# A change to a kernel

A Trainium2 kernel in Tile for eight cores. Each change is traced through the code before it is run; then its result is given, and at the end why.

## The inputs

From the reference program:

~~~python
kernel_name = 'mk_hybrid_d1_jaxref_r8_02353d'
~~~

The reference program's inputs, by name, type and shape, before any split over the cores:

~~~text
L0_attn_a_u: bfloat16 [16, 256, 128]
L0_attn_a_A_log: bfloat16 [64]
L0_attn_a_D: bfloat16 [128]
L0_attn_a_C_re: bfloat16 [128, 64]
L0_attn_a_C_im: bfloat16 [128, 64]
L0_attn_a_log_dt: bfloat16 [128]
L0_attn_b_W_attn: bfloat16 [768, 128]
L0_attn_b_W_proj: bfloat16 [128, 512]
L0_ffn_Wg: bfloat16 [128, 8]
L0_ffn_bg: bfloat16 [8]
L0_ffn_W1: bfloat16 [8, 128, 256]
L0_ffn_b1: bfloat16 [8, 256]
L0_ffn_W2: bfloat16 [8, 256, 128]
L0_ffn_b2: bfloat16 [8, 128]
~~~

## The kernel

This version passes the check below.

~~~python
import math
import ml_dtypes
import numpy as np
import concourse.bass as bass
import concourse.tile as tile
from concourse import mybir
BF = mybir.dt.bfloat16
F32 = mybir.dt.float32
U32 = mybir.dt.uint32
I32 = mybir.dt.int32
PEAK = 38.0
ACT = mybir.ActivationFunctionType
ALU = mybir.AluOpType
AX = mybir.AxisListType
PE = mybir.EngineType.PE
ENG = mybir.EngineType
bf16 = ml_dtypes.bfloat16
def input_shard_spec():
    return {"L0_attn_a_u": (("core_a", "core_b", "hbm"), None, None)}
def _tables():
    k = np.arange(256)[:, None].astype(np.float64)
    l = np.arange(256)[None, :].astype(np.float64)
    ang = (2 * k + 1) * (2 * l + 1) * np.pi / 1024
    sym = np.stack([np.cos(ang), np.sin(ang)], 0)
    cs = sym.transpose(1, 0, 2).reshape(128, 2, 2, 256)
    th = (2 * k + 1) * l * np.pi / 512
    fk = np.stack([np.cos(th), np.sin(th)], 0) / 256.0
    fk = fk.reshape(2, 128, 2, 256).transpose(3, 0, 2, 1)
    fk = fk.reshape(32, 8, 4, 128).transpose(0, 2, 1, 3).reshape(32, 8 * 512)
    fk = np.tile(fk[None], (4, 1, 1)).reshape(128, 8 * 512)
    p = np.arange(128)
    bm = (p[:, None] // 32 == np.arange(4)[None, :]).astype(np.float64)
    io8 = np.broadcast_to(np.arange(8.0)[None], (128, 8))
    hm = ((p[:, None] // 8) % 8 == np.arange(8)[None, :]).astype(np.float64)
    h16 = (p[:, None] // 8 == np.arange(16)[None, :]).astype(np.float64)
    low = (p[:, None] % 32 < 16).astype(np.float64)
    f32 = np.concatenate([bm, io8, hm, h16, low, 1 - low], 1).astype(np.float32)
    ident = np.eye(128)
    q = np.arange(64)
    triq = np.where(q[None, :] >= (p[:, None] % 64), 0.0, -30000.0)
    blk = (p[:, None] // 8 == p[None, :] // 8).astype(np.float64)
    low = (p % 32 < 16).astype(np.float64)
    px = (p[:, None] == p[None, :] + 16) * low[None, :]
    py = (p[:, None] == p[None, :] - 16) * (1 - low)[None, :]
    bfc = np.concatenate([ident, triq, px, py, blk], 1).astype(bf16)
    return cs.reshape(128, 1024).astype(bf16), fk.astype(bf16), f32, bfc
def kernel(tc: tile.TileContext, ins: dict, outs: list) -> None:
    nc = tc.nc
    out = outs[0]
    x_in = ins["L0_attn_a_u"]
    cs_np, fk_np, f32_np, bfc_np = _tables()
    cs_d = nc.inline_tensor(cs_np, name="cs_tab")
    fk_d = nc.inline_tensor(fk_np, name="fk_tab")
    f32_d = nc.inline_tensor(f32_np, name="f32_tab")
    bfc_d = nc.inline_tensor(bfc_np, name="bfc_tab")
    with tc.sbuf_pool(name="const", bufs=1) as cp, tc.sbuf_pool(name="work", bufs=1) as wp:
        alog = cp.tile([128, 1], BF, name="alog")
        for h, q in enumerate((nc.scalar, nc.gpsimd)):
            q.dma_start(alog[64 * h:64 * h + 64, :], ins["L0_attn_a_A_log"][:].unsqueeze(1))
        ldt = cp.tile([128, 128], BF, name="ldt")
        nc.sync.dma_start(ldt[:], ins["L0_attn_a_log_dt"][:].partition_broadcast(128))
        nc.scalar.preload_act_table_set("natural_log_exp_and_others")
        xx = cp.tile([128, 2, 2, 128], BF, name="xx")
        nc.sync.dma_start(xx[:].rearrange("p b c m -> p b (c m)"), x_in.rearrange("b (p c) m -> p b (c m)", c=2))
        x = [xx[:, b] for b in range(2)]
        cdup = cp.tile([128, 2, 64], BF, name="cdup")
        nc.scalar.dma_start(cdup[:], ins["L0_attn_a_C_re"][:, :].unsqueeze(1).to_broadcast([128, 2, 64]))
        bfc = cp.tile([128, 576], BF, name="bfc")
        nc.sync.dma_start(bfc[:], bfc_d[:, :])
        ident = bfc[:, 0:128]
        mz = bfc[:, 128:192]
        perm = (bfc[:, 192:320], bfc[:, 320:448])
        blk = bfc[:, 448:576]
        cs = cp.tile([128, 2, 2, 256], BF, name="cs")
        nc.scalar.dma_start(cs[:], cs_d[:, :].rearrange("p (l c k) -> p l c k", l=2, c=2))
        fk = cp.tile([128, 4, 8, 128], BF, name="fk")
        fkv = fk_d[:, :].rearrange("p (c b k) -> p c b k", b=8, c=4)
        nc.sync.dma_start(fk[:, 2:4], fkv[:, 2:4])
        f32c = cp.tile([128, 38], F32, name="f32c")
        nc.scalar.dma_start(f32c[:], f32_d[:, :])
        bm = f32c[:, 0:4]
        io8 = f32c[:, 4:12]
        hm = f32c[:, 12:20]
        h16 = f32c[:, 20:36]
        nc.sync.dma_start(fk[:, 0:2], fkv[:, 0:2])
        dbc = cp.tile([128, 128], BF, name="dbc")
        nc.sync.dma_start(dbc[:], ins["L0_attn_a_D"][:].partition_broadcast(128))
        wa = cp.tile([128, 6, 128], BF, name="wa")
        nc.sync.dma_start(wa[:], ins["L0_attn_b_W_attn"].rearrange("(s o) c -> o s c", o=128))
        wpr = cp.tile([128, 4, 128], BF, name="wpr")
        nc.sync.dma_start(wpr[:], ins["L0_attn_b_W_proj"].rearrange("c (s k) -> c s k", s=4))
        wgr = cp.tile([128, 8], BF, name="wgr")
        nc.sync.dma_start(wgr[:], ins["L0_ffn_Wg"][:, :])
        wgb = cp.tile([128, 8], BF, name="wgb")
        nc.sync.dma_start(wgb[:], ins["L0_ffn_Wg"][127, :].partition_broadcast(128))
        wg = cp.tile([128, 2, 8], BF, name="wg")
        nc.gpsimd.memset(wg[:, 1, :], 0.0)
        nc.sync.dma_start(wg[127:128, 0, :], ins["L0_ffn_bg"][:].unsqueeze(0))
        w1r = cp.tile([128, 8, 256], BF, name="w1r")
        nc.sync.dma_start(w1r[0:127], ins["L0_ffn_W1"][:, 0:127, :].rearrange("e d h -> d e h"))
        w1l = cp.tile([128, 8, 256], BF, name="w1l")
        nc.sync.dma_start(w1l[:], ins["L0_ffn_W1"][:, 127, :].partition_broadcast(128))
        w1 = cp.tile([128, 8, 256], BF, name="w1")
        nc.sync.dma_start(w1[127:128], ins["L0_ffn_b1"][:, :].unsqueeze(0))
        w2 = cp.tile([128, 16, 128], BF, name="w2")
        nc.sync.dma_start(w2[:], ins["L0_ffn_W2"].rearrange("e (c p) d -> p (e c) d", p=128))
        b2 = cp.tile([8, 128], BF, name="b2")
        nc.sync.dma_start(b2[:], ins["L0_ffn_b2"][:, :])
        jv = wp.tile([128, 40], F32, name="jv")
        nc.gpsimd.iota(jv[:, 0:32], [[-8, 32]], base=0, channel_multiplier=0, allow_small_or_imprecise_dtypes=True)
        nc.gpsimd.iota(jv[:, 32:40], [[-1, 8]], base=0, channel_multiplier=0, allow_small_or_imprecise_dtypes=True)
        eps = wp.tile([128, 1], F32, name="eps")
        nc.vector.memset(eps[:], 1e-5)
        warm = wp.tile([128, 512], BF, name="warm")
        nc.vector.memset(warm[:], 0.0)
        kd = wp.tile([128, 8, 4, 32], BF, name="kd")
        nc.vector.memset(kd[:, :, :, 16:32], 0.0)
        vmt = [wp.tile([128, 2, 544], BF, name="vm%d" % b) for b in range(2)]
        vzt = [wp.tile([128, 2, 544], BF, name="vz%d" % b) for b in range(2)]
        vm = [t_[:, :, 0:512].rearrange("p t (j x) -> p t j x", j=4) for t_ in vmt]
        vz = [t_[:, :, 0:512].rearrange("p t (j x) -> p t j x", j=4) for t_ in vzt]
        xnc = {n: wp.tile([128, 2, 128], BF, name=n + "xn") for n in ("m1a", "m1b", "m2a", "m2b")}
        def ln_bn(src, pfx):
            st = wp.tile([128, 2, 6], F32, name=pfx + "st")
            for t in range(2):
                nc.vector.bn_stats(st[:, t, :], src[:, t, :])
            return st
        def ln_aggr(st, pfx):
            mv = wp.tile([128, 2, 2], F32, name=pfx + "mv")
            for t in range(2):
                nc.vector.bn_aggr(mv[:, t, :], st[:, t, :])
            return mv
        def ln_stats(src, pfx):
            return ln_aggr(ln_bn(src, pfx), pfx)
        def ln_rstd(mv, pfx):
            rs = wp.tile([128, 2], F32, name=pfx + "rs")
            nc.scalar.activation(rs[:], mv[:, :, 1], ACT.Ln, bias=eps[:])
            nc.scalar.activation(rs[:], rs[:], ACT.Exp, scale=-0.5)
            return rs
        mhalf = wp.tile([128, 2], F32, name="mhalf")
        nc.vector.memset(mhalf[:], -0.5)
        def pool_rstd(mv, pfx):
            rs = wp.tile([128, 2], F32, name=pfx + "rs")
            nc.gpsimd.tensor_scalar(rs[:], mv[:, :, 1], 1e-5, None, ALU.add)
            nc.gpsimd.tensor_tensor(rs[:], rs[:], mhalf[:], ALU.pow)
            return rs
        def ln_apply(eng, src, dst, mv, rs, m=128):
            for t in range(2):
                r = eng.tensor_scalar(dst[:, t, 0:m], src[:, t, 0:m], mv[:, t, 0:1], rs[:, t:t + 1],
                                  ALU.subtract, ALU.mult)
            return r
        def layernorm(src, dst, pfx, m=128):
            mv = ln_stats(src, pfx)
            ln_apply(nc.vector, src, dst, mv, ln_rstd(mv, pfx), m)
        k1 = wp.tile([128, 4, 128], BF, name="k1")
        x1 = [wp.tile([128, 2, 128], F32, name="x1_%d" % b) for b in range(2)]
        wpz = wp.tile([128, 2, 4, 128], BF, name="wpz")
        wat = wp.tile([128, 6, 128], BF, name="wat")
        wpt = wp.tile([128, 4, 128], BF, name="wpt")
        with tc.psum_pool(name="ps_k", bufs=1) as pk, tc.manual_schedule(engines={PE, ENG.DVE, ENG.Activation, ENG.Pool}):
            kf = pk.tile([128, 4, 128], F32, name="kf")
            def heat(n):
                for _ in range(n):
                    nc.tensor.matmul(kf[:].rearrange("p a b -> p (a b)"), lhsT=warm[:, 0:128], rhs=warm[:],
                                     start=True, stop=True)
            heat(8)
            nega = wp.tile([128, 1], F32, name="nega")
            dtg = wp.tile([128, 16, 4], F32, name="dtg")
            for h in range(2):
                ps = slice(64 * h, 64 * h + 64)
                nc.scalar.activation(dtg[ps], ldt[ps, :].rearrange("p (mi g) -> p g mi", mi=4)[:, 16 * h:16 * h + 16, :],
                                     ACT.Exp)
            nc.scalar.activation(nega[:], alog[:], ACT.Exp)
            ar1 = wp.tile([128, 64, 32], F32, name="ar1")
            ar2 = wp.tile([128, 64, 8], F32, name="ar2")
            dtf = dtg[:].rearrange("p g m -> p (g m)").unsqueeze(2)
            e1 = wp.tile([128, 16, 128], BF, name="e1")
            e2 = wp.tile([128, 64, 8], BF, name="e2")
            e2c = wp.tile([128, 16, 4, 8], BF, name="e2c")
            u = wp.tile([128, 2, 2, 128], BF, name="u")
            def ar1_part(eng, q):
                s = slice(16 * q, 16 * q + 16)
                eng.tensor_tensor(ar1[:, s, :], dtf[:, s].to_broadcast([128, 16, 32]),
                                  jv[:, 0:32].unsqueeze(1).to_broadcast([128, 16, 32]), ALU.mult)
            def e1_part(q):
                nc.scalar.activation(e1[:].rearrange("p g x -> p (g x)")[:, 512 * q:512 * q + 512],
                                     ar1[:, 16 * q:16 * q + 16, :].rearrange("p s a -> p (s a)"), ACT.Exp, scale=nega[:])
            ar1_part(nc.vector, 0)
            nc.gpsimd.tensor_tensor(ar2[:], dtf.to_broadcast([128, 64, 8]),
                                    jv[:, 32:40].unsqueeze(1).to_broadcast([128, 64, 8]), ALU.mult)
            ar1_part(nc.gpsimd, 2)
            ar1_part(nc.gpsimd, 3)
            e1_part(0)
            ar1_part(nc.vector, 1)
            e1_part(1)
            nc.scalar.activation(e2[:], ar2[:], ACT.Exp, scale=nega[:])
            e1_part(2)
            e1_part(3)
            ct0 = pk.tile([128, 128], BF, name="tpw")
            nc.tensor.transpose(ct0[:], cdup[:].rearrange("p h n -> p (h n)"), ident)
            heat(8)
            cts = wp.tile([128, 16, 4], BF, name="cts")
            for h in range(2):
                ps = slice(64 * h, 64 * h + 64)
                nc.vector.tensor_copy(cts[ps], ct0[ps, :].rearrange("p (mi g) -> p g mi", mi=4)[:, 16 * h:16 * h + 16, :])
            mvs = [ln_stats(x[b], "l%d" % b) for b in range(2)]
            nc.vector.tensor_tensor(e2c[:].rearrange("p g m b -> p (g m) b"), e2[:],
                                    cts[:].rearrange("p g m -> p (g m)").unsqueeze(2).to_broadcast([128, 64, 8]), ALU.mult)
            rss = [pool_rstd(mvs[b], "l%d" % b) for b in range(2)]
            ln_apply(nc.vector, x[0], u[:, 0], mvs[0], rss[0])
            for tl in xnc.values():
                nc.gpsimd.memset(tl[:, :, 127:128], 1.0)
            for b in range(2):
                for tl in (vmt[b], vzt[b]):
                    nc.gpsimd.memset(tl[:], 0.0)
            ub = wp.tile([128, 2, 4, 128], BF, name="ub")
            def fwd(b):
                up = pk.tile([128, 4, 128], F32, name="up%d" % b)
                for c in range(4):
                    for lc in range(2):
                        nc.tensor.matmul(up[:, c], lhsT=cs[:, lc, c // 2, (c % 2)::2],
                                         rhs=u[:, b, lc, :], start=(lc == 0), stop=(lc == 1))
                nc.scalar.copy(ub[:, b], up[:])
            for h in range(2):
                ps = slice(64 * h, 64 * h + 64)
                kp = pk.tile([128, 16, 4, 8], F32, name="kp", bufs=2)
                for g in range(16):
                    nc.tensor.matmul(kp[:, g].rearrange("p m b -> p (m b)"), lhsT=e1[ps, g, :],
                                     rhs=e2c[ps, g].rearrange("p m b -> p (m b)"), start=True, stop=True)
                if h == 0:
                    nc.vector.tensor_tensor(kd[:, :, :, 0:16].rearrange("p b m g -> p g m b"), kp[:],
                                            bm.unsqueeze(1).unsqueeze(3).to_broadcast([128, 16, 4, 8]), ALU.mult)
                else:
                    for m in range(4):
                        ps = slice(32 * m, 32 * m + 32)
                        nc.scalar.copy(kd[ps, :, m, 16:32].rearrange("p b g -> p g b"), kp[ps, :, m, :])
            fwd(0)
            ln_apply(nc.vector, x[1], u[:, 1], mvs[1], rss[1])
            wgd = wp.tile([128, 8], F32, name="wgd")
            pa = [wp.tile([128, 4, 128], BF, name="pa%d" % b) for b in range(2)]
            pb = [wp.tile([128, 4, 128], BF, name="pb%d" % b) for b in range(2)]
            yy = [wp.tile([128, 4, 128], BF, name="yy%d" % b) for b in range(2)]
            dbw = wp.tile([128, 128], F32, name="dbw")
            nc.vector.tensor_scalar(dbw[:], dbc[:], 1.0 / 256, None, ALU.mult)
            kfc = [pk.tile([128, 128], F32, name="kp", bufs=2) for _ in range(2)]
            for c in (2, 3, 0, 1):
                dst = kf[:, c, :] if c > 1 else kfc[c][:]
                for b in range(8):
                    nc.tensor.matmul(dst, lhsT=fk[:, c, b, :], rhs=kd[:, b].rearrange("p m g -> p (m g)"),
                                     start=(b == 0), stop=(b == 7))
                if c == 3:
                    nc.scalar.copy(k1[:, 2:4, :], kf[:, 2:4, :])
                    fwd(1)
                    b = 0
                    nc.vector.tensor_tensor(pa[b][:, 2:4], ub[:, b, 2:4], k1[:, 2:4], ALU.mult)
                    nc.vector.tensor_tensor(pb[b][:, 0:2], ub[:, b, 0:2], k1[:, 2:4], ALU.mult)
                if c < 2:
                    nc.vector.tensor_tensor(k1[:, c, :], kfc[c][:], dbw[:], ALU.add)
            wps = pk.tile([128, 4, 128], F32, name="up0")
            wpv = wps[:].rearrange("p a b -> p (a b)").bitcast(BF)
            wps2 = pk.tile([128, 4, 128], BF, name="tpw")
            for s in range(6):
                nc.tensor.transpose(wpv[:, 128 * s:128 * s + 128], wa[:, s, :], ident)
            for s in range(4):
                nc.tensor.transpose(wps2[:, s, :], wpr[:, s, :], ident)
            heat(2)
            nc.scalar.copy(wat[:], wpv[:, 0:768].rearrange("p (s c) -> p s c", s=6))
            nc.scalar.copy(wpt[:], wps2[:])
            yps = []
            for b in range(2):
                yp = pk.tile([128, 2, 128], F32, name="yp%d" % b)
                yps.append(yp)
                nc.vector.tensor_tensor(pa[b][:, 0:2], ub[:, b, 0:2], k1[:, 0:2], ALU.mult)
                if b == 0:
                    nc.vector.tensor_tensor(yy[b][:, 0:2], pa[b][:, 0:2], pa[b][:, 2:4], ALU.subtract)
                nc.vector.tensor_tensor(pb[b][:, 2:4], ub[:, b, 2:4], k1[:, 0:2], ALU.mult)
                if b == 0:
                    nc.vector.tensor_tensor(yy[b][:, 2:4], pb[b][:, 0:2], pb[b][:, 2:4], ALU.add)
                if b:
                    heat(3)
                    nc.vector.tensor_tensor(pa[b][:, 2:4], ub[:, b, 2:4], k1[:, 2:4], ALU.mult)
                    nc.vector.tensor_tensor(x1[0][:], x[0], yps[0][:], ALU.add)
                    mva = ln_stats(x1[0], "m1a")
                    nc.vector.tensor_tensor(pb[b][:, 0:2], ub[:, b, 0:2], k1[:, 2:4], ALU.mult)
                    nc.vector.tensor_tensor(yy[b][:, 0:2], pa[b][:, 0:2], pa[b][:, 2:4], ALU.subtract)
                    nc.vector.tensor_tensor(yy[b][:, 2:4], pb[b][:, 0:2], pb[b][:, 2:4], ALU.add)
                for lc in range(2):
                    for c in range(4):
                        nc.tensor.matmul(yp[:, lc], lhsT=cs[:, c % 2, c // 2, lc::2], rhs=yy[b][:, c],
                                         start=(c == 0), stop=(c == 3))
            nc.gpsimd.tensor_tensor(wgd[0:127], wgr[0:127], wgb[0:127], ALU.subtract)
            nc.gpsimd.tensor_copy(wg[0:127, 0, :], wgd[0:127])
            nc.gpsimd.tensor_tensor(wg[0:127, 1, :], wgd[0:127], wg[0:127, 0, :], ALU.subtract)
            for e in range(0, 8, 2):
                nc.gpsimd.tensor_tensor(w1[0:127, e:e + 2], w1r[0:127, e:e + 2], w1l[0:127, e:e + 2], ALU.subtract)
            for i in range(2):
                nc.gpsimd.tensor_scalar(wpz[:, i], wpt[:], f32c[:, 36 + i:37 + i], None, ALU.mult)
            for b in range(2):
                for tl in (vmt[b][:, 0], vmt[b][:, 1]):
                    for lo in (16, 256):
                        nc.gpsimd.memset(tl[:, lo:lo + 272].rearrange("p (j y) -> p j y", j=2)[:, :, 0:128].rearrange(
                            "p j (c e) -> p j c e", c=4)[:, :, :, 0:8], 1.0)
                for z in range(2):
                    for lo in (16, 256):
                        nc.gpsimd.memset(vzt[b][64 * z:64 * z + 64, z, lo:lo + 272].rearrange("p (j y) -> p j y", j=2)
                                         [:, :, 0:128].rearrange("p j (c e) -> p j c e", c=4)[:, :, :, 0:8], 1.0)
            nc.vector.tensor_tensor(x1[1][:], x[1], yps[1][:], ALU.add)
        every = [wp.tile([128, 8, 256], BF, name="every%d" % b) for b in range(2)]
        mine = [wp.tile([128, 2, 128], BF, name="mine%d" % b) for b in range(2)]
        x2 = [wp.tile([128, 2, 128], F32, name="x2_%d" % b) for b in range(2)]
        x3 = [wp.tile([128, 2, 128], F32, name="x3_%d" % b) for b in range(2)]
        scale = 1.0 / math.sqrt(8.0)
        with tc.psum_pool(name="ps", bufs=1, reuse_waits="tile") as pp, tc.manual_schedule(engines={PE}):
            def bank(name, shape=(128, 512), dt=F32, tag="a"):
                return pp.tile(list(shape), dt, tag=tag, name=name, bufs=2 if tag == "a" else 1)
            def big(name, shape):
                return pp.tile(list(shape), F32, tag="st", name=name, bufs=2)
            def heat2(n):
                hb = big("heat", (128, 2, 512))
                for i in range(n):
                    nc.tensor.matmul(hb[:, i % 2], lhsT=warm[:, 0:128], rhs=warm[:], start=True, stop=True)
            def after(inst, prev):
                tc.add_manual_dep(inst.ins, prev.ins.name, mybir.DependencyInfo(
                    mybir.DependencyClass.NoSync, mybir.DependencyReason.DATA), reason="order")
            applied = {}
            tail = []
            def ln_transpose(src, pfx, bg, xn=None, mv=None, split=False, hot=0):
                m = 128 if xn is None else 127
                if xn is None:
                    xn = wp.tile([128, 2, 128], BF, name=pfx + "xn")
                mv = mv or ln_stats(src, pfx)
                rs = pool_rstd(mv, pfx) if bg or pfx == "at0" else ln_rstd(mv, pfx)
                if hot:
                    heat2(hot)
                if split:
                    yield
                if bg:
                    yield
                applied[pfx] = ln_apply(nc.vector, src, xn, mv, rs, m)
                if bg:
                    yield
                xt = wp.tile([128, 256], BF, name=pfx + "xt")
                tp = bank(pfx + "tp", (128, 2, 128), BF)
                for t in range(2):
                    nc.tensor.transpose(tp[:, t, :], xn[:, t, :], ident)
                if pfx in ("m1a", "m2b"):
                    heat2(2)
                dst = xt[:].rearrange("p (m t) -> p t m", t=2)
                if bg or pfx == "at0":
                    applied[pfx + "xt"] = nc.vector.tensor_copy(dst, tp[:])
                else:
                    nc.scalar.copy(dst, tp[:])
                yield
                return xt
            def moe(xs, xo, pfx, bg, alt=False):
                xt = yield from ln_transpose(xs, pfx, bg, xnc[pfx], mva if pfx == "m1a" else None,
                                            hot=4 if pfx == "m2b" else 0)
                hs, ts, ys = {}, {}, {}
                split = pfx == "m2b"
                sm = bank(pfx + "sm", (128, 2, 8), tag="a" if bg or alt else "v1")
                for t in range(2):
                    for c in range(2):
                        nc.tensor.matmul(sm[:, t, :], lhsT=xt[:, t::2], rhs=wg[:, c, :], start=(c == 0), stop=(c == 1))
                def hidden(g, half=None):
                    if half is None:
                        hp = big(pfx + "hp", (128, 2, 2, 256))
                        h = wp.tile([128, 2, 2, 256], BF, name="h", bufs=4)
                        for i in range(2):
                            for c in range(2):
                                nc.tensor.matmul(hp[:, i, c], lhsT=w1[:, 2 * g + i, c * 128:c * 128 + 128], rhs=xt[:],
                                                 start=True, stop=True)
                        if (pfx, g) == ("m1a", 0):
                            nc.scalar.activation(h[:, 0], hp[:, 0], ACT.Relu)
                            nc.vector.tensor_scalar(h[:, 1], hp[:, 1], 0.0, None, ALU.max)
                        elif alt:
                            for i in range(2):
                                nc.scalar.activation(h[:, i], hp[:, i], ACT.Relu)
                        else:
                            nc.scalar.activation(h[:], hp[:], ACT.Relu)
                        hs[g] = h
                        return
                    if not half:
                        hs[g] = wp.tile([128, 2, 2, 256], BF, name="h", bufs=4)
                    hp = bank(pfx + "hp", (128, 2, 256))
                    for c in range(2):
                        nc.tensor.matmul(hp[:, c], lhsT=w1[:, 2 * g + half, c * 128:c * 128 + 128], rhs=xt[:],
                                         start=True, stop=True)
                    if (bg and not tail) or (half and not bg):
                        nc.vector.tensor_scalar(hs[g][:, half], hp[:], 0.0, None, ALU.max)
                    else:
                        nc.scalar.activation(hs[g][:, half], hp[:], ACT.Relu)
                def scale_act(g):
                    tm = wp.tile([128, 4, 128], BF, name="tm", bufs=6)
                    y = ys.pop(g)
                    for i in range(2):
                        for t in range(2):
                            nc.scalar.activation(tm[:, 2 * i + t], y[:, i, t], ACT.Copy, scale=comb[:, 2 * g + i, t:t + 1])
                    ts[g] = tm
                def outp(g):
                    tag = "v%d" % (g - 2) if alt and g > 1 else "v1" if not alt and not bg and g == 3 else "a"
                    y = bank(pfx + "y", (128, 2, 2, 128), tag=tag)
                    h = hs.pop(g)
                    for i in range(2):
                        for t in range(2):
                            for c in range(2):
                                nc.tensor.matmul(y[:, i, t, :], lhsT=h[:, i, c, t::2],
                                                 rhs=w2[:, 4 * g + 2 * i + c, :], start=(c == 0), stop=(c == 1))
                    ys[g] = y
                def scale_y(g):
                    tm = wp.tile([128, 4, 128], BF, name="tm", bufs=6)
                    r = nc.vector.tensor_tensor(tm[:], ys.pop(g)[:].rearrange("p i t m -> p (i t) m"),
                                            comb[:, 2 * g:2 * g + 2, :].rearrange("p e t -> p (e t)").unsqueeze(2)
                                            .to_broadcast([128, 4, 128]), ALU.mult)
                    if bg and scaled:
                        after(r, scaled[0])
                    ts[g] = tm
                if split:
                    hidden(0, 0)
                    hidden(0, 1)
                m8 = wp.tile([128, 2, 8], F32, name=pfx + "m8")
                ix = wp.tile([128, 2, 8], U32, name=pfx + "ix")
                for t in range(2):
                    nc.vector.max(m8[:, t, :], sm[:, t, :])
                ed = wp.tile([128, 2], F32, name=pfx + "ed")
                nc.vector.tensor_tensor(ed[:], m8[:, :, 1], m8[:, :, 0], ALU.subtract)
                if not bg:
                    nc.scalar.activation(ed[:], ed[:], ACT.Exp)
                for t in range(2):
                    nc.vector.max_index(ix[:, t, :], m8[:, t, :], sm[:, t, :])
                ixf = wp.tile([128, 2, 2], F32, name=pfx + "ixf")
                nc.vector.tensor_copy(ixf[:], ix[:, :, 0:2])
                oh = wp.tile([128, 2, 2, 8], F32, name=pfx + "oh")
                nc.vector.tensor_tensor(oh[:].rearrange("p t i e -> p (t i) e"),
                                        io8.unsqueeze(1).to_broadcast([128, 4, 8]),
                                        ixf[:].rearrange("p t i -> p (t i)").unsqueeze(2).to_broadcast([128, 4, 8]),
                                        ALU.is_equal)
                if bg:
                    hidden(0, 0)
                    yield
                    hidden(0, 1)
                    yield
                    nc.scalar.activation(ed[:], ed[:], ACT.Exp)
                    hidden(1, 0)
                elif not split:
                    hidden(0)
                    yield
                    hidden(1)
                    yield
                else:
                    yield
                    hidden(1)
                    yield
                if alt:
                    hidden(2)
                    outp(0)
                    yield
                sp = wp.tile([128, 2], F32, name=pfx + "sp")
                nc.vector.tensor_scalar(sp[:], ed[:], 1.0, None, ALU.add)
                w01 = wp.tile([128, 2], F32, name=pfx + "w01")
                nc.vector.reciprocal(w01[:], sp[:])
                tw = wp.tile([128, 2, 8], F32, name=pfx + "tw")
                for t in range(2):
                    r = nc.vector.scalar_tensor_tensor(tw[:, t], oh[:, t, 1], ed[:, t:t + 1], oh[:, t, 0], ALU.mult, ALU.add)
                    if alt:
                        after(r, applied["at0xt"])
                comb = wp.tile([128, 8, 2], F32, name=pfx + "comb")
                nc.vector.tensor_tensor(comb[:].rearrange("p e t -> p t e"), tw[:],
                                        w01[:].unsqueeze(2).to_broadcast([128, 2, 8]), ALU.mult)
                cbb = wp.tile([128, 2, 8], BF, name=pfx + "cbb")
                nc.vector.tensor_copy(cbb[:], comb[:].rearrange("p e t -> p t e"))
                def comb_t():
                    ctp = bank(pfx + "ctp", (8, 2, 128), BF, tag="a" if bg or alt else "v1")
                    for t in range(2):
                        nc.tensor.transpose(ctp[:, t, :], cbb[:, t, :], ident)
                    cbt = wp.tile([8, 2, 128], BF, name=pfx + "cbt")
                    nc.vector.tensor_copy(cbt[:], ctp[:])
                    return cbt
                def acc_b2():
                    for t in range(2):
                        nc.tensor.matmul(acc[:, t], lhsT=cbt[:, t, :], rhs=b2[:], start=(t == 0), stop=False,
                                         skip_group_check=True)
                def pair(k, a, b):
                    if (a, b) == (0, 1):
                        r = wp.tile([128, 4, 128], BF, name="tm", bufs=6)
                        nc.gpsimd.tensor_tensor(r[:], ts[a][:], ts[b][:], ALU.add)
                        ts[k] = r
                def acc_g(g):
                    for i in range(2):
                        nc.tensor.matmul(acc[:].rearrange("p t m -> p (t m)"), lhsT=ident,
                                         rhs=ts[g][:, 2 * i:2 * i + 2].rearrange("p t m -> p (t m)"),
                                         start=False, stop=(g == 3 and i == 1), skip_group_check=True)
                if bg:
                    for g in range(3):
                        yield
                        outp(g)
                        scale_y(g)
                        if g == 1:
                            pair(0, 0, 1)
                        yield
                        hidden(g + 1, 1)
                        if g < 2:
                            yield
                            hidden(g + 2, 0)
                    cbt = comb_t()
                    yield
                    outp(3)
                    scale_y(3)
                    pair(2, 2, 3)
                    yield
                else:
                    if not alt:
                        hidden(2)
                        outp(0)
                    scale_y(0)
                    if not alt:
                        yield
                    hidden(3)
                    yield
                    cbt = comb_t()
                    outp(1)
                    scale_y(1)
                    if not alt:
                        outp(2)
                    yield
                    if alt:
                        outp(2)
                        scale_y(2)
                        pair(0, 0, 1)
                        yield
                        outp(3)
                        scale_y(3)
                        yield
                    acc = bank(pfx + "acc", (128, 2, 128), tag="a" if alt else "v0")
                    if not alt:
                        scale_act(2)
                        outp(3)
                        scale_y(3)
                    acc_b2()
                    acc_g(0)
                    yield
                    if not alt:
                        acc_g(1)
                    acc_g(2)
                    yield
                    acc_g(3)
                if bg:
                    acc = bank(pfx + "acc", (128, 2, 128))
                    acc_b2()
                    for g in (0, 2, 3):
                        acc_g(g)
                    yield
                r = nc.vector.tensor_tensor(xo[:], xs[:], acc[:], ALU.add)
                if bg:
                    after(r, applied["m2b"])
                yield
            xta = {}
            kbs = {}
            qt = {}
            kt = {}
            ctm = {}
            prepped = {}
            def diag(ap):
                return ap.rearrange("p (j y) -> p j y", j=4)[:, :, 0:128].rearrange(
                    "p j (c e) -> p j c e", c=4)[:, :, :, 0:8]
            def prep(b, bg):
                pfx = "at%d" % b
                xt = yield from ln_transpose(x2[b], pfx, bg, split=not bg)
                xta[b] = xt
                xz = wp.tile([128, 2, 64], BF, name="xz%d" % b)
                nc.gpsimd.tensor_copy(xz[:], xt[:].rearrange("p (c h m) -> p c h m", c=2, h=2)[:, :, 0, :])
                qt[b] = wp.tile([128, 4, 256], BF, name="qt%d" % b)
                kt[b] = wp.tile([128, 8, 256], BF, name="kt%d" % b)
                kb = kbs[b] = wp.tile([128, 256], BF, name="kb%d" % b)
                kp = bank("kps", (128, 256), tag="a" if bg else "v0")
                nc.tensor.matmul(kp[:], lhsT=wat[:, 4, :], rhs=xt[:], start=True, stop=True)
                def q_mm(sp):
                    qp = bank("qps", (128, 2, 256))
                    for s in range(2):
                        nc.tensor.matmul(qp[:, s], lhsT=wat[:, 2 * sp + s, :], rhs=xt[:], start=True, stop=True)
                    return qp
                if bg:
                    nc.vector.tensor_copy(kb[:], kp[:])
                    nc.vector.tensor_copy(qt[b][:, 0:2], q_mm(0)[:])
                    for i in (0, 4):
                        nc.vector.tensor_scalar(kt[b][:, i, :], kb[:], hm[:, i:i + 1], None, ALU.mult)
                    yield
                    nc.vector.tensor_copy(qt[b][:, 2:4], q_mm(1)[:])
                    yield
                else:
                    qps = [q_mm(sp) for sp in range(2)]
                    nc.scalar.copy(qt[b][:, 0:2], qps[0][:])
                    for i in (0, 4):
                        nc.vector.tensor_scalar(kt[b][:, i, :], kp[:], hm[:, i:i + 1], None, ALU.mult)
                    nc.scalar.copy(kb[:], kp[:])
                    yield
                    nc.vector.tensor_copy(qt[b][:, 2:4], qps[1][:])
                for i in (1, 5):
                    nc.vector.tensor_scalar(kt[b][:, i, :], kb[:], hm[:, i:i + 1], None, ALU.mult)
                yield
                vp = bank("vps", (128, 3, 128))
                for t in range(2):
                    nc.tensor.matmul(vp[:, t, :], lhsT=xt[:, 128 * t:128 * t + 128], rhs=wat[:, 5, :], start=True, stop=True)
                nc.tensor.matmul(vp[:, 2, :], lhsT=xz[:].rearrange("p c m -> p (c m)"), rhs=wat[:, 5, :], start=True, stop=True)
                def heads(ap):
                    return ap.rearrange("p (c j d) -> p j c d", c=4, j=4)
                for t in range(2):
                    nc.vector.tensor_copy(diag(vmt[b][:, t]), heads(vp[:, t]))
                for z in range(2):
                    ps = slice(64 * z, 64 * z + 64)
                    prepped[b] = nc.vector.tensor_copy(diag(vzt[b][ps, z]), heads(vp[ps, 2]))
                for i in (2, 6, 3, 7):
                    nc.gpsimd.tensor_tensor(kt[b][:, i, :], kb[:], hm[:, i:i + 1].to_broadcast([128, 256]), ALU.mult)
                ctm[b] = wp.tile([128, 2, 4, 256], BF, name="ctm%d" % b)
                yield
            mx = wp.tile([128, 2, 2], F32, name="mx")
            def guard(b):
                r = nc.vector.tensor_reduce(mx[:, b, 0:1], qt[b][:], AX.XY, ALU.max, apply_absolute_value=True)
                after(r, prepped[1])
                yield
                r = nc.vector.tensor_reduce(mx[:, b, 1:2], kbs[b][:], AX.X, ALU.max, apply_absolute_value=True)
                after(r, prepped[1])
                yield
            flag = wp.tile([1, 1], I32, name="flag")
            def verdict():
                bd = wp.tile([128, 2], BF, name="bd")
                nc.vector.tensor_tensor(bd[:], mx[:, :, 0], mx[:, :, 1], ALU.mult)
                yield
                bt = bank("bt", (1, 2, 128))
                for b in range(2):
                    nc.tensor.matmul(bt[:, b], lhsT=bd[:, b:b + 1], rhs=blk, start=True, stop=True)
                pk_ = wp.tile([1, 1], F32, name="pk_")
                nc.vector.tensor_reduce(pk_[:], bt[:].rearrange("p b n -> p (b n)"), AX.X, ALU.max)
                nc.vector.tensor_scalar(pk_[:], pk_[:], PEAK / scale, None, ALU.is_le)
                nc.vector.tensor_copy(flag[:], pk_[:])
                yield
            def exact_attention(pending):
                vt = [wp.tile([128, 2, 128], BF, name="vt%d" % b) for b in range(2)]
                ob = [wp.tile([128, 2, 512], BF, name="ob%d" % b) for b in range(2)]
                for b in range(2):
                    vp = bank("sv", (128, 2, 128))
                    for t in range(2):
                        nc.tensor.matmul(vp[:, t], lhsT=xta[b][:, 128 * t:128 * t + 128], rhs=wat[:, 5, :],
                                         start=True, stop=True)
                    nc.vector.tensor_copy(vt[b][:], vp[:])
                with tc.For_i(0, 16, 1) as h:
                    for b in range(2):
                        km = wp.tile([128, 256], BF, name="km", bufs=2)
                        nc.vector.tensor_scalar(km[:], kbs[b][:], h16[:, bass.ds(h, 1)], None, ALU.mult)
                        with tc.For_i(0, 4, 1) as g:
                            for t in range(2):
                                sp_ = bank("ss", (128, 256))
                                nc.tensor.matmul(sp_[:], lhsT=qt[b][:, bass.ds(g, 1), t::2].rearrange("p a q -> p (a q)"),
                                                 rhs=km[:], start=True, stop=True)
                                sm = wp.tile([128, 256], F32, name="ssm", bufs=2)
                                nc.vector.tensor_copy(sm[:], sp_[:])
                                nc.gpsimd.affine_select(sm[:], sm[:], [[-1, 256]], ALU.is_ge, -3.0e38, base=t,
                                                        channel_multiplier=2)
                                nm = wp.tile([128, 4], F32, name="snm", bufs=2)
                                nc.vector.tensor_reduce(nm[:, 0:1], sm[:], AX.X, ALU.max)
                                nc.vector.tensor_scalar(nm[:, 1:2], nm[:, 0:1], -scale, None, ALU.mult)
                                pe_ = wp.tile([128, 256], BF, name="spe", bufs=2)
                                nc.scalar.activation(pe_[:], sm[:], ACT.Exp, scale=scale, bias=nm[:, 1:2],
                                                     accum_out=nm[:, 2:3])
                                nc.vector.reciprocal(nm[:, 3:4], nm[:, 2:3])
                                tp = bank("stp", (128, 2, 128), BF)
                                for i in range(2):
                                    nc.tensor.transpose(tp[:, i], pe_[:, 128 * i:128 * i + 128], ident)
                                ptt = wp.tile([128, 2, 128], BF, name="sptt", bufs=2)
                                nc.vector.tensor_copy(ptt[:], tp[:])
                                po = bank("spo", (128, 8))
                                for i in range(2):
                                    nc.tensor.matmul(po[:], lhsT=ptt[:, i], rhs=vt[b][:, i, bass.ds(h * 8, 8)],
                                                     start=(i == 0), stop=(i == 1))
                                nc.vector.tensor_scalar(ob[b][:, t, bass.ds(g * 128 + h * 8, 8)], po[:], nm[:, 3:4], None,
                                                        ALU.mult)
                with tc.For_i(0, 4, 1) as g:
                    for b in range(2):
                        for t in range(2):
                            tp = bank("sot", (128, 128), BF)
                            nc.tensor.transpose(tp[:], ob[b][:, t, bass.ds(g * 128, 128)], ident)
                            ot = wp.tile([128, 128], BF, name="sot_", bufs=2)
                            nc.vector.tensor_copy(ot[:], tp[:])
                            pj = bank("spj", (128, 128))
                            nc.tensor.matmul(pj[:], lhsT=ot[:], rhs=wpt[:, bass.ds(g, 1), :].rearrange("p a c -> p (a c)"),
                                             start=True, stop=True)
                            nc.vector.tensor_tensor((x3, x2)[b][b][:, t], (x3, x2)[b][b][:, t], pj[:], ALU.add)
                nc.vector.memset(ctm[0][:], 0.0)
                nc.vector.memset(qt[1][:], 0.0)
                for t in range(2):
                    nc.vector.memset(diag(vmt[1][:, t]), 0.0)
                    nc.vector.memset(diag(vzt[1][:, t]), 0.0)
                for pt in pending:
                    nc.gpsimd.memset(pt[:], 1.0)
            oacc = {}
            def scores(b, sp, j, pi):
                q2 = qt[b][:, 2 * sp:2 * sp + 2, :]
                if True:
                    cr = [(ci, slice(64 * ci, 64 * ci + 64), dict(skip_group_check=True, tile_position=(64 * ci, 0)))
                          for ci in range(2)]
                    if j < 4:
                        st = big("st", (128, 2, 2, 256))
                        for ci, r, kw in cr:
                            nc.tensor.matmul(st[:, ci, :, 64:256], lhsT=kt[b][r, 4 * pi + j, 0:128],
                                             rhs=q2[r, :, 64:256], start=True, stop=True, **kw)
                        for ci, r, kw in cr:
                            nc.tensor.matmul(st[:, ci, :, 0:64], lhsT=kt[b][r, 4 * pi + j, 128:256],
                                             rhs=q2[r, :, 192:256], start=True, stop=True, **kw)
                        pt = wp.tile([128, 2, 2, 256], BF, name="pt", bufs=10)
                    else:
                        st = big("stz", (128, 2, 4, 2, 64))
                        for z in range(2):
                            for ci, r, kw in cr:
                                nc.tensor.matmul(st[64 * z:64 * z + 64, ci], lhsT=ident[r, r],
                                                 rhs=mz[r].unsqueeze(1).to_broadcast([64, 8, 64]), start=True, stop=False,
                                                 skip_group_check=True, tile_position=(64 * ci, 64 * z))
                        for jj in range(4):
                            for z in range(2):
                                for ci, r, kw in cr:
                                    nc.tensor.matmul(st[64 * z:64 * z + 64, ci, jj],
                                                     lhsT=kt[b][r, 4 * pi + jj, 128 * z:128 * z + 64],
                                                     rhs=q2[r, :, 128 * z:128 * z + 64], start=False, stop=(jj == 3),
                                                     skip_group_check=True, tile_position=(64 * ci, 64 * z))
                        pt = wp.tile([128, 2, 4, 2, 64], BF, name="pt", bufs=10)
                    sl = "p a b c -> p (a b c)" if j < 4 else "p a b c d -> p (a b c d)"
                    nc.scalar.activation(pt[:].rearrange(sl), st[:].rearrange(sl), ACT.Exp, scale=scale)
                    if j < 4:
                        pm = pt[:, :, :, 0:128].rearrange("p c s (h q) -> p (c s) h q", h=2)
                        nc.gpsimd.affine_select(pm, pm, [[0, 4], [0, 2], [1, 64]], ALU.is_ge, 0.0, base=64,
                                                channel_multiplier=-1)
                    return pt
            late = []
            def pvs(b, sp, j, pts):
                if j == 0:
                    oacc[b, sp] = [pp.tile([128, 2, 256], F32, name="v%d" % t) for t in range(2)]
                bk = oacc[b, sp]
                def mm(i, kk, c, q, rhs, start, stop):
                    o = slice(32 * c, 32 * c + 32)
                    nc.tensor.matmul(bk[i][o, :, q], lhsT=kk[:, o], rhs=rhs, start=start, stop=stop,
                                     skip_group_check=True, tile_position=(0, 32 * c))
                if j < 4:
                    for c in range(4):
                        mm(j // 2, vm[b][:, 0, j], c, slice(64, 256), pts[c % 2][:, c // 2, :, 64:256], j == 0, False)
                    for c in range(4):
                        mm(j // 2, vm[b][:, 1, j], c, slice(192, 256), pts[c % 2][:, c // 2, :, 0:64], False, j == 3)
                else:
                    for jj in range(4):
                        for z in range(2):
                            for c in range(4):
                                mm(jj // 2, vz[b][:, z, jj], c, slice(128 * z, 128 * z + 64), pts[c % 2][:, c // 2, jj],
                                   jj == 2 and z == 0, jj == 1 and z == 1)
                if j in (4, 3):
                    i = int(j == 3)
                    if i == 0:
                        late[:] = [wp.tile([128, 2, 256], BF, name="ob", bufs=4) for _ in range(2)]
                    ob = list(late)
                    end = (b, sp, i) == (1, 1, 1)
                    parts = ((0, 1), (1, 2)) if sp == 1 else ((0, 2),)
                    for lo, up in parts if end else ((0, 2),):
                        nc.vector.tensor_copy(ob[i][:, lo:up], bk[i][:, lo:up])
                    if i:
                        fin.append((b, sp, ob, parts))
                    if end:
                        tail.append(1)
                        run(bg2, 1)
                        finish()
            fin = []
            scaled = {}
            def finish():
                while fin:
                    b, sp, ob, parts = fin.pop()
                    if True:
                        sums = bank("sums", (128, 2, 256), tag="v0" if (b, sp) == (1, 1) else "a")
                        rc = wp.tile([128, 2, 256], F32, name="rc", bufs=2)
                        rb = wp.tile([128, 2, 256], BF, name="rb", bufs=2)
                        for k, lo, up in ((0, 0, 2),) + tuple((1,) + p for p in parts):
                            nc.tensor.matmul(sums[:, lo:up].rearrange("p s q -> p (s q)"), lhsT=perm[k],
                                             rhs=ob[k][:, lo:up].rearrange("p s q -> p (s q)"), start=(k == 0),
                                             stop=(k == 1), skip_group_check=True)
                        for lo, up in parts:
                            nc.scalar.activation(rc[:, lo:up], sums[:, lo:up], ACT.Ln)
                            nc.scalar.activation(rb[:, lo:up], rc[:, lo:up], ACT.Exp, scale=-1.0)
                            for k in range(2):
                                last = nc.vector.tensor_tensor(ctm[b][:, k, 2 * sp + lo:2 * sp + up], ob[k][:, lo:up], rb[:, lo:up],
                                                        ALU.mult)
                        if tail:
                            scaled[0] = last
            flight = []
            def attention(bs, lag):
                pend = []
                for b in bs:
                    for sp in range(2):
                        for j in (0, 1, 4, 2, 3):
                            p0 = scores(b, sp, j, 0)
                            if len(pend) >= lag:
                                pvs(*pend.pop(0))
                            yield None
                            pend.append((b, sp, j, (p0, scores(b, sp, j, 1))))
                            finish()
                            flight[:] = [pt for e in pend for pt in e[3]]
                            yield b, sp, j
                while pend:
                    pvs(*pend.pop(0))
            def proj(b, sp, step=True):
                op = bank("op", (128, 2, 128))
                n = 0
                for s in (2 * sp, 2 * sp + 1):
                    for t in range(2):
                        for k in range(2):
                            nc.tensor.matmul(op[:, t, :], lhsT=ctm[b][:, k, s, t::2], rhs=wpz[:, k, s, :],
                                             start=n == 0, stop=n > 3 and k == 1, skip_group_check=True)
                            n += 1
                    if s == 2 * sp and step:
                        yield
                nc.vector.tensor_tensor(x3[b][:], (x2, x3)[sp][b][:], op[:], ALU.add)
                yield
            def send(b):
                o = out.rearrange("(r b) (p c) m -> b p r (c m)", b=2, c=2)[b]
                cuts = (0, 128) if b == 0 else (0, 32, 64, 96, 128)
                parts = [slice(lo, up) for lo, up in zip(cuts, cuts[1:])]
                with tc.collective(replica_groups=[list(range(8))], shared_outs=[every[b][:]], sems=len(parts)) as cc:
                    for ps, sem in zip(parts, cc.sems):
                        cc.remote_dma_broadcast_einops(every[b][ps], mine[b][ps].rearrange("p t m -> p (t m)"),
                                                       remote_sem=sem, repeat="R p f -> S p R f")
                    for i, (ps, sem) in enumerate(zip(parts, cc.sems)):
                        cc.wait_inc(sem, 16, acquire=[every[b][ps]])
                        (nc.sync, nc.scalar)[i % 2].dma_start(o[ps], every[b][ps])
                yield
            def chain(*gs):
                for g in gs:
                    yield from g
            def run(g, n=10 ** 9):
                for _ in range(n):
                    try:
                        next(g)
                    except StopIteration:
                        return False
                return True
            def pause(n):
                for _ in range(n):
                    yield
            mA, mB = moe(x1[0], x2[0], "m1a", False), moe(x1[1], x2[1], "m1b", False, True)
            pA = prep(0, False)
            for g, n in ((mA, 3), (mB, 1), (mA, 6), (mB, 2),
                         (pA, 1), (mB, 1), (pA, 1), (mB, 1), (pA, 2)):
                with tc.high_priority(offset=400 if g is pA else 0):
                    run(g, n)
            done = []
            def mark(g):
                yield from g
                done.append(1)
            bg1 = chain(pA, mB, mark(prep(1, True)), guard(0), guard(1), verdict())
            bg2 = chain(pause(1), proj(0, 1), moe(x3[0], mine[0], "m2a", True), send(0))
            bg = bg1
            pp0 = [proj(b, 0) for b in range(2)]
            hz = bank("hz", (128, 512), tag="v1")
            for n, at in enumerate(attention((0, 1), 2)):
                if n == 1:
                    for _ in range(2):
                        nc.tensor.matmul(hz[:], lhsT=warm[:, 0:128], rhs=warm[:], start=True, stop=True)
                with tc.high_priority(offset=200):
                    run(bg, 1)
                    while at == (0, 1, 2) and not done:
                        run(bg1, 1)
                if at and at[1:] in ((1, 2), (1, 3)):
                    run(pp0[at[0]], 1)
                if at == (1, 0, 1):
                    run(bg1)
                    ok = nc.values_load(flag[0:1, 0:1], min_val=0, max_val=1)
                    with tc.If(ok == 0, preferred_fallthrough_block=False):
                        exact_attention(list(flight))
                    bg = bg2
            run(bg2, 1)
            heat2(2)
            run(proj(1, 1, False))
            run(bg2, 1)
            mB = moe(x3[1], mine[1], "m2b", False)
            run(mB, 1)
            run(bg2)
            run(chain(mB, send(1)))
~~~

## The check

Each version is built for the chip and then run in the instruction-level simulator with its race detector on. The run must end, and the outputs must be finite and agree with the reference within bounds. A version can fail by a data race, a semaphore race, a deadlock, NaN or inf, wrong values, a read of memory that it has not written, or a refusal by the build. The simulator fills memory that was never written with NaN and refuses most reads of bytes that still belong to an earlier tile. Tile gives a tile its slot at its first write; tiles of one tag take their slots in the order in which the code first writes them, while other ready work may be reordered; a deadlock over slots is found when the kernel is built.

## Change 1, to the kernel above

~~~diff
--- before.py
+++ after.py
@@ -587,13 +587,12 @@
                     nc.vector.tensor_copy(qt[b][:, 2:4], q_mm(1)[:])
                     yield
                 else:
-                    qps = [q_mm(sp) for sp in range(2)]
-                    nc.scalar.copy(qt[b][:, 0:2], qps[0][:])
+                    nc.scalar.copy(qt[b][:, 0:2], q_mm(0)[:])
                     for i in (0, 4):
                         nc.vector.tensor_scalar(kt[b][:, i, :], kp[:], hm[:, i:i + 1], None, ALU.mult)
                     nc.scalar.copy(kb[:], kp[:])
                     yield
-                    nc.vector.tensor_copy(qt[b][:, 2:4], qps[1][:])
+                    nc.vector.tensor_copy(qt[b][:, 2:4], q_mm(1)[:])
                 for i in (1, 5):
                     nc.vector.tensor_scalar(kt[b][:, i, :], kb[:], hm[:, i:i + 1], None, ALU.mult)
                 yield
@@ -841,14 +840,14 @@
             mA, mB = moe(x1[0], x2[0], "m1a", False), moe(x1[1], x2[1], "m1b", False, True)
             pA = prep(0, False)
             for g, n in ((mA, 3), (mB, 1), (mA, 6), (mB, 2),
-                         (pA, 1), (mB, 1), (pA, 1), (mB, 1), (pA, 2)):
+                         (pA, 1), (mB, 1), (pA, 1), (mB, 1), (pA, 1)):
                 with tc.high_priority(offset=400 if g is pA else 0):
                     run(g, n)
             done = []
             def mark(g):
                 yield from g
                 done.append(1)
-            bg1 = chain(pA, mB, mark(prep(1, True)), guard(0), guard(1), verdict())
+            bg1 = chain(pA, pause(1), mB, mark(prep(1, True)), guard(0), guard(1), verdict())
             bg2 = chain(pause(1), proj(0, 1), moe(x3[0], mine[0], "m2a", True), send(0))
             bg = bg1
             pp0 = [proj(b, 0) for b in range(2)]
@@ -858,7 +857,7 @@
                     for _ in range(2):
                         nc.tensor.matmul(hz[:], lhsT=warm[:, 0:128], rhs=warm[:], start=True, stop=True)
                 with tc.high_priority(offset=200):
-                    run(bg, 1)
+                    run(bg, 2 if n == 0 else 1)
                     while at == (0, 1, 2) and not done:
                         run(bg1, 1)
                 if at and at[1:] in ((1, 2), (1, 3)):
~~~

### Trace

1. Hunk 1, foreground branch of `prep`: `q_mm(0)` and `q_mm(1)` (PSUM tag "a", 2 slots) are no longer issued together. The second moves past the yield, next to its DVE copy into `qt[b][:, 2:4]`. Hunk 2: the last `(pA, 2)` becomes `(pA, 1)`, and `pause(1)` enters `bg1` between `pA` and `mB`. Hunk 3: trip n = 0 of the attention loop runs `bg` twice. No shape, pool or collective changes.

2. Yields of `pA`: 1 at `split`, 2 at the end of `ln_transpose`, 3 after `nc.scalar.copy(kb[:], kp[:])`, 4 after `kt` 1 and 5, 5 at the end. Before, attention began at yield 4; now it begins at 3. At n = 0 the two runs reach 4 and then 5, so both versions stand at 5 after n = 0. At n = 1 `pA` ends and the pause yields. `mB` starts at n = 2 instead of n = 1.

3. Does the first score read something unwritten? `scores(0,0,0,0)` is now traced before `q_mm(1)`. It reads `kt[0]` index 0 and `qt[0][:, 0:2]`, both written before yield 3. Then n = 0 writes `qt` 2:4, `kt` 1 and 5, the diagonals of `vmt` and `vzt`, `kt` 2, 6, 3, 7, and creates `ctm[0]`. `scores(0,0,0,1)` reads index 4, already written. j = 1 reads 1 and 5 after n = 1. j = 4 reads 0..7 after n = 3. `qt` 2:4 is first read at sp = 1, after n = 9. Every writer comes first in the code.

4. Do the tag "a" tiles jam? The order is now at0tp, qps0, then qps1, vps, then ctp and y1 of m1b at n = 2. qps0 is freed by an ACT copy, qps1 and vps by DVE copies. None of those needs a later PE instruction. The PE order is fixed, but each wait is on an earlier PE result, so two slots suffice.

5. Tags "v0" and "v1" are sharper: `outp(2)` and `outp(3)` of `mB` use them, and so does `oacc`. Five `mB` yields are spent before attention. Then n = 2 issues ctp and y1 (yield 6), n = 3 issues y2 in v0 (yield 7), and n = 4 issues y3 in v1 (yield 8). With lag 2, `pvs(0,0,0)` runs in the third attention step, after n = 3 and before n = 4.

6. For v0 the order is y2 at n = 3, then the `oacc` write. The accumulator waits for `scale_y(2)`, a DVE operation on finished PE work, so this holds by one trip.

7. For v1, both `oacc` tiles are declared in `pvs(0,0,0)`, before y3. Would y3 then wait for an accumulator whose last matmuls come later in PE order? The slot is taken at first write. `mm(j // 2, ...)` writes only `bk[0]` at j = 0, and again only `bk[0]` at j = 1. `bk[1]` is first written in `pvs(0,0,4)` at jj = 2, in the fifth step, after n = 7. y3 is written at n = 4 and read by `scale_y(3)` in the same segment. The v1 order is hz (n = 1), y3 (n = 4), `oacc` (after n = 7), with no cycle.

8. The acc of m1b in tag "a" is now open at n = 5, 6, 7. `finish` first asks for sums after n = 12, so only acc holds a slot. `prep(1, True)` has seven yields: n = 8..14. kps and qps0 fall at n = 11, qps1 at n = 12, sums before n = 13, vps at n = 14. Each is drained by DVE or ACT without later PE work.

9. Is bg1 still complete when required? `done` is set at n = 15, before `(0,1,2)` at n = 17. The guards take n = 15..18 and the verdict n = 19 and 20. Batch 1 scores begin after n = 19, when `qt[1]` and `kt[1]` exist. `run(bg1)` at `(1,0,1)`, n = 23, still precedes the read of `flag`. `prepped[1]` exists before `guard(0)`.

10. Do ring tiles or accumulation flags change? "h", "tm" and "pt" keep their order within their own streams, and no m2a tile has started. Each `oacc` bank still gets its starting matmul after the previous tenant is released. The Trainium skill's PSUM page says `first_mm` clears bits for a bank and quadrants; no other group shares those banks while open.

11. The riskiest access is y3 in v1 after `oacc` is declared; `mm(j // 2, ...)` at j = 0 and 1 leaves v1 untouched until after n = 7. y2 keeps its place before `pvs(0,0,0)`. No fault is found, so a pass is forecast.

Verdict before the run: it passes the check (chance of passing: 88 in 100).

### Result

The version passed the check.

## Why change 1 passed

A near version deadlocked:

~~~text
concourse.bass_interp.DeadlockException: Deadlock detected!
Tile m1by_808 (needed by I-809, InstMatmult from kernel.py::406) is waiting for a slot of tag 'v0' of pool 'ps' (bufs=1); all of that tag's slots are held by v0_798.
If the tiles on a line above must be live at the same time, raise bufs= for their tag or give some of them another tag.
Core 0, ins I-810, InstMatmult from kernel.py::406 deadlocked waiting for instruction I-809, InstMatmult from kernel.py::406 to start in instruction I-810
Core 0, ins I-811, InstMatmult from kernel.py::406 deadlocked waiting for instruction I-810, InstMatmult from kernel.py::406 to start in instruction I-811
[cut]
~~~

From that version to this one:

~~~diff
--- before.py
+++ after.py
@@ -858,5 +858,5 @@
                         nc.tensor.matmul(hz[:], lhsT=warm[:, 0:128], rhs=warm[:], start=True, stop=True)
                 with tc.high_priority(offset=200):
-                    run(bg, 1)
+                    run(bg, 2 if n == 0 else 1)
                     while at == (0, 1, 2) and not done:
                         run(bg1, 1)
~~~

The tightest place is tag `'v0'` of pool `ps`, which has one slot and which m1b's `outp(2)` shares with the first accumulator from `pvs(0, 0, 0)`. PE is under `manual_schedule`, and a slot is taken at first write, so the PE order decides.

`mB` has spent five yields before attention. With `run(bg, 2 if n == 0 else 1)`, `pA` takes yields 4 and 5 at n = 0. The pause yields at n = 1, `outp(1)` runs at n = 2 and `outp(2)` at n = 3. At lag 2, `pvs(0, 0, 0)` is issued after n = 3 and before n = 4. `outp(2)` therefore comes first, and `scale_y(2)` frees the slot on DVE.

The near version has only `run(bg, 1)`. `pA` reaches yield 5 at n = 1, the pause is at n = 2, and `outp(1)` runs at n = 3. The accumulator then takes v0, and `outp(2)` at n = 4 must wait. The accumulator is released only after later PE matmuls and its copy in `pvs(0, 0, 4)`, which sit behind the blocked matmul. The message shows this: `m1by_808` waits for `'v0'`, held by `v0_798`. The deciding rule, slots at first write in code order, comes from the stated check; the message confirms the cycle.

The trace in hindsight. The forecast was right. Steps 5 and 6 decided it: y2 at n = 3, `pvs(0,0,0)` before n = 4, "so this holds by one trip". The near version loses exactly that trip and deadlocks on `'v0'`. Step 7's v1 order also recounts: `bk[1]` is first written in `pvs(0,0,4)`, after n = 7, while y3 is issued at n = 4. Step 11 ranks v1 as the riskiest, although v0 is where the near version broke; step 6 had already closed it. The counts in steps 2, 3, 8 and 9 hold, including verdict at n = 19 and 20 and `run(bg1)` at n = 23. The pass settles the tag "a" and readiness doubts for the simulator; a chip run is not run.

To carry over. When a change delays an interleaved generator under a fixed PE order, recount its yields against the loop trips: each short-lived tile in a one-slot tag must be issued before the long-lived accumulator first writes that slot, or after the last matmuls that the accumulator's release depends on.
